# Reordering of the vector engine's rotary-embedding and chunk-selection sequences in the attention stage, with one tensor-engine wait moved into its loop

A Trainium2 kernel in raw Bass, reviewed for correctness before it was run.

## The reference

~~~python
import numpy as np
import jax
import jax.numpy as jnp
def _softmax(x, axis=-1):
    return jax.nn.softmax(x, axis=axis)
def _gelu(x):
    return jax.nn.gelu(x, approximate=True)
def _silu(x):
    return jax.nn.silu(x)
def _sigmoid(x):
    return jax.nn.sigmoid(x)
def _layernorm(x, axis=-1, eps=1e-05):
    m = jnp.mean(x, axis=axis, keepdims=True)
    v = jnp.var(x, axis=axis, keepdims=True)
    return (x - m) / jnp.sqrt(v + eps)
def _scatter_add(tgt, idx, src, axis=0):
    return tgt.at[idx].add(src)
def _segment_sum(src, seg, n):
    return jax.ops.segment_sum(src, seg, n)
kernel_name = 'mk_seq_postln_d2_jaxref_r4_d34d0b'
def setup_inputs(seed: int=0):
    np.random.seed(seed)
    _w = jnp.asarray
    def _L0_attn_setup():
        import jax, jax.numpy as jnp
        import numpy as np
        IN_FEATURES = 1024
        OUT_FEATURES = 1024
        WEIGHT_SPARSITY = 0.9
        key = jax.random.key(seed)
        kx, kw, km, kb = jax.random.split(key, 4)
        x = jax.random.normal(kx, (4, 512, IN_FEATURES), dtype=jnp.float32)
        dense_w = jax.random.normal(kw, (OUT_FEATURES, IN_FEATURES), dtype=jnp.float32)
        mask = jax.random.uniform(km, (OUT_FEATURES, IN_FEATURES)) >= WEIGHT_SPARSITY
        weight = dense_w * mask.astype(jnp.float32)
        bias = jax.random.uniform(kb, (OUT_FEATURES,), dtype=jnp.float32)
        return {'x': x, 'weight': weight, 'bias': bias}
    _L0_attn_in = _L0_attn_setup()
    def _L0_ffn_setup():
        import jax, jax.numpy as jnp
        import numpy as np
        RMS_EPS = 1e-05
        key = jax.random.key(seed)
        k1, k2, k3, k4 = jax.random.split(key, 4)
        B, S, H, I = (1, 512, 1024, 3584)
        x = jax.random.normal(k1, (B, S, H), dtype=jnp.float32)
        ln_w = jnp.ones((H,), dtype=jnp.float32)
        gate_w = jax.random.normal(k2, (I, H), dtype=jnp.float32) * 0.02
        up_w = jax.random.normal(k3, (I, H), dtype=jnp.float32) * 0.02
        down_w = jax.random.normal(k4, (H, I), dtype=jnp.float32) * 0.02
        return {'x': x, 'ln_w': ln_w, 'gate_w': gate_w, 'up_w': up_w, 'down_w': down_w}
    _L0_ffn_in = _L0_ffn_setup()
    def _L1_attn_setup():
        import jax, jax.numpy as jnp
        import numpy as np
        import math
        HIDDEN = 1024
        N_HEADS = 32
        N_KV_HEADS = 8
        HEAD_DIM = HIDDEN // N_HEADS
        GROUPS = N_HEADS // N_KV_HEADS
        ROPE_THETA = 10000.0
        TOKEN_BUDGET = 128
        INIT_BUDGET = 128
        RECENT_BUDGET = 128
        CHUNK = 16
        B, S = (1, 512)
        def _rotate_half(x):
            x1, x2 = jnp.split(x, 2, axis=-1)
            return jnp.concatenate([-x2, x1], axis=-1)
        def _rope(seq_len, dtype):
            inv_freq = 1.0 / ROPE_THETA ** (jnp.arange(0, HEAD_DIM, 2, dtype=jnp.float32) / HEAD_DIM)
            freqs = jnp.arange(seq_len, dtype=jnp.float32)[:, None] * inv_freq[None, :]
            emb = jnp.concatenate([freqs, freqs], axis=-1)
            return (jnp.cos(emb).astype(dtype), jnp.sin(emb).astype(dtype))
        key = jax.random.key(seed)
        ks = jax.random.split(key, 5)
        sc = 0.02
        return {'hidden_states': jax.random.normal(ks[0], (B, S, HIDDEN), dtype=jnp.float32), 'wq': jax.random.normal(ks[1], (N_HEADS * HEAD_DIM, HIDDEN), dtype=jnp.float32) * sc, 'wk': jax.random.normal(ks[2], (N_KV_HEADS * HEAD_DIM, HIDDEN), dtype=jnp.float32) * sc, 'wv': jax.random.normal(ks[3], (N_KV_HEADS * HEAD_DIM, HIDDEN), dtype=jnp.float32) * sc, 'wo': jax.random.normal(ks[4], (HIDDEN, N_HEADS * HEAD_DIM), dtype=jnp.float32) * sc}
    _L1_attn_in = _L1_attn_setup()
    def _L1_ffn_setup():
        import jax, jax.numpy as jnp
        import numpy as np
        NUM_EXPERTS = 8
        RANK = 32
        ALPHA = 16.0
        TOP_K = 2
        TEMPERATURE = 1.0
        GAMMA = 0.5
        SOFT_TOPK_TEMP = 0.5
        N_GRAM = 2
        EPS = 1e-06
        key = jax.random.key(seed)
        ks = jax.random.split(key, 6)
        d_in, d_out = (1024, 1024)
        Bsz, T = (4, 512)
        x = jax.random.normal(ks[0], (Bsz, T, d_in), dtype=jnp.float32)
        W = jax.random.normal(ks[1], (d_out, d_in), dtype=jnp.float32) / np.sqrt(d_in)
        b = jax.random.normal(ks[2], (d_out,), dtype=jnp.float32) * 0.01
        A = jax.random.normal(ks[3], (d_in, RANK), dtype=jnp.float32) / np.sqrt(d_in)
        Bmat = jax.random.normal(ks[4], (RANK, d_out), dtype=jnp.float32) * 0.01
        LiMEs = jax.random.normal(ks[5], (NUM_EXPERTS, RANK), dtype=jnp.float32) * 0.1
        return {'x': x, 'W': W, 'b': b, 'A': A, 'Bmat': Bmat, 'LiMEs': LiMEs}
    _L1_ffn_in = _L1_ffn_setup()
    _d = {'L0_attn_x': _L0_attn_in['x'], 'L0_attn_weight': _L0_attn_in['weight'], 'L0_attn_bias': _L0_attn_in['bias'], 'L0_ffn_ln_w': _L0_ffn_in['ln_w'], 'L0_ffn_gate_w': _L0_ffn_in['gate_w'], 'L0_ffn_up_w': _L0_ffn_in['up_w'], 'L0_ffn_down_w': _L0_ffn_in['down_w'], 'L1_attn_wq': _L1_attn_in['wq'], 'L1_attn_wk': _L1_attn_in['wk'], 'L1_attn_wv': _L1_attn_in['wv'], 'L1_attn_wo': _L1_attn_in['wo'], 'L1_ffn_W': _L1_ffn_in['W'], 'L1_ffn_b': _L1_ffn_in['b'], 'L1_ffn_A': _L1_ffn_in['A'], 'L1_ffn_Bmat': _L1_ffn_in['Bmat'], 'L1_ffn_LiMEs': _L1_ffn_in['LiMEs']}
    _x0 = _d['L0_attn_x']
    _d['L0_attn_x'] = jax.random.normal(jax.random.fold_in(jax.random.key(seed), 1), (4, 512, 1024), dtype=_x0.dtype)
    del _x0
    return _d
def reference(L0_attn_x, L0_attn_weight, L0_attn_bias, L0_ffn_ln_w, L0_ffn_gate_w, L0_ffn_up_w, L0_ffn_down_w, L1_attn_wq, L1_attn_wk, L1_attn_wv, L1_attn_wo, L1_ffn_W, L1_ffn_b, L1_ffn_A, L1_ffn_Bmat, L1_ffn_LiMEs):
    def _L0_attn_ref(x, weight, bias):
        import jax, jax.numpy as jnp
        import numpy as np
        IN_FEATURES = 1024
        OUT_FEATURES = 1024
        WEIGHT_SPARSITY = 0.9
        return jnp.einsum('bsi,oi->bso', x, weight) + bias
    def _L0_ffn_ref(x, ln_w, gate_w, up_w, down_w):
        import jax, jax.numpy as jnp
        import numpy as np
        RMS_EPS = 1e-05
        var = jnp.mean(jnp.square(x), axis=-1, keepdims=True)
        nx = x * jax.lax.rsqrt(var + RMS_EPS) * ln_w
        g = jnp.einsum('bsh,ih->bsi', nx, gate_w)
        u = jnp.einsum('bsh,ih->bsi', nx, up_w)
        return jnp.einsum('bsi,hi->bsh', jax.nn.silu(g) * u, down_w)
    def _L1_attn_ref(hidden_states, wq, wk, wv, wo):
        import jax, jax.numpy as jnp
        import numpy as np
        import math
        HIDDEN = 1024
        N_HEADS = 32
        N_KV_HEADS = 8
        HEAD_DIM = HIDDEN // N_HEADS
        GROUPS = N_HEADS // N_KV_HEADS
        ROPE_THETA = 10000.0
        TOKEN_BUDGET = 128
        INIT_BUDGET = 128
        RECENT_BUDGET = 128
        CHUNK = 16
        B, S = (1, 512)
        def _rotate_half(x):
            x1, x2 = jnp.split(x, 2, axis=-1)
            return jnp.concatenate([-x2, x1], axis=-1)
        def _rope(seq_len, dtype):
            inv_freq = 1.0 / ROPE_THETA ** (jnp.arange(0, HEAD_DIM, 2, dtype=jnp.float32) / HEAD_DIM)
            freqs = jnp.arange(seq_len, dtype=jnp.float32)[:, None] * inv_freq[None, :]
            emb = jnp.concatenate([freqs, freqs], axis=-1)
            return (jnp.cos(emb).astype(dtype), jnp.sin(emb).astype(dtype))
        b, s, _ = hidden_states.shape
        dtype = hidden_states.dtype
        NEG = jnp.finfo(dtype).min
        q = (hidden_states @ wq.T).reshape(b, s, N_HEADS, HEAD_DIM).transpose(0, 2, 1, 3)
        k = (hidden_states @ wk.T).reshape(b, s, N_KV_HEADS, HEAD_DIM).transpose(0, 2, 1, 3)
        v = (hidden_states @ wv.T).reshape(b, s, N_KV_HEADS, HEAD_DIM).transpose(0, 2, 1, 3)
        cos, sin = _rope(s, dtype)
        q = q * cos[None, None] + _rotate_half(q) * sin[None, None]
        k = k * cos[None, None] + _rotate_half(k) * sin[None, None]
        k = jnp.repeat(k, GROUPS, axis=1)
        v = jnp.repeat(v, GROUPS, axis=1)
        scores = jnp.einsum('bhqd,bhkd->bhqk', q, k) / math.sqrt(HEAD_DIM)
        q_pos = jnp.arange(s)[:, None]
        k_pos = jnp.arange(s)[None, :]
        causal = k_pos <= q_pos
        masked = jnp.where(causal[None, None], scores, NEG)
        pad = -s % CHUNK
        padded = jnp.pad(masked, ((0, 0), (0, 0), (0, 0), (0, pad)), constant_values=NEG)
        n_chunks = (s + pad) // CHUNK
        chunk_max = padded.reshape(b, N_HEADS, s, n_chunks, CHUNK).max(axis=-1)
        k_top = min(max(3, TOKEN_BUDGET // CHUNK), n_chunks)
        _, topk_idx = jax.lax.top_k(chunk_max, k_top)
        chunk_mask = jnp.any(topk_idx[..., None] == jnp.arange(n_chunks), axis=-2)
        tok_mask = jnp.repeat(chunk_mask, CHUNK, axis=-1)[..., :s]
        init_mask = k_pos < INIT_BUDGET
        recent_mask = k_pos > q_pos - RECENT_BUDGET
        allowed = causal[None, None] & (tok_mask | init_mask[None, None] | recent_mask[None, None])
        final = jnp.where(allowed, scores, NEG)
        attn = jax.nn.softmax(final, axis=-1)
        out = jnp.einsum('bhqk,bhkd->bhqd', attn, v)
        out = out.transpose(0, 2, 1, 3).reshape(b, s, N_HEADS * HEAD_DIM)
        return out @ wo.T
    def _L1_ffn_ref(x, W, b, A, Bmat, LiMEs):
        import jax, jax.numpy as jnp
        import numpy as np
        NUM_EXPERTS = 8
        RANK = 32
        ALPHA = 16.0
        TOP_K = 2
        TEMPERATURE = 1.0
        GAMMA = 0.5
        SOFT_TOPK_TEMP = 0.5
        N_GRAM = 2
        EPS = 1e-06
        Bsz, T, d_in = x.shape
        E = LiMEs.shape[0]
        scaling = ALPHA / RANK
        H = jnp.einsum('btd,od->bto', x, W) + b
        z = jnp.einsum('btd,dr->btr', x, A)
        anchors = jnp.arange(N_GRAM - 1, T, N_GRAM)
        H_slice = H[:, anchors, :E]
        delta_slice = jnp.einsum('bar,er->bae', z[:, anchors], LiMEs)
        H_scale = jnp.maximum(jnp.max(jnp.abs(H_slice)), EPS)
        d_scale = jnp.maximum(jnp.max(jnp.abs(delta_slice)), EPS)
        logits = ((1.0 - GAMMA) * (H_slice / H_scale) + GAMMA * (delta_slice / d_scale)) / TEMPERATURE
        probs = jax.nn.softmax(logits, axis=-1)
        topk_vals, _ = jax.lax.top_k(probs, TOP_K)
        thresh = topk_vals[..., -1:]
        mask = jax.nn.sigmoid((probs - thresh) / SOFT_TOPK_TEMP)
        weights = probs * mask
        weights = weights / (jnp.sum(weights, axis=-1, keepdims=True) + 1e-09)
        weights_full = jnp.repeat(weights, N_GRAM, axis=1)
        p_mix = jnp.einsum('bte,er->btr', weights_full, LiMEs)
        delta = jnp.einsum('btr,ro->bto', z * p_mix, Bmat) * scaling
        return H + delta
    x = L0_attn_x
    x = _layernorm(x + _L0_attn_ref(x, L0_attn_weight, L0_attn_bias), axis=-1)
    x = _layernorm(x + _L0_ffn_ref(x, L0_ffn_ln_w, L0_ffn_gate_w, L0_ffn_up_w, L0_ffn_down_w), axis=-1)
    x = _layernorm(x + _L1_attn_ref(x, L1_attn_wq, L1_attn_wk, L1_attn_wv, L1_attn_wo), axis=-1)
    x = _layernorm(x + _L1_ffn_ref(x, L1_ffn_W, L1_ffn_b, L1_ffn_A, L1_ffn_Bmat, L1_ffn_LiMEs), axis=-1)
    return x
_drawn_inputs = setup_inputs
def setup_inputs(seed=0):
    import zlib
    import numpy as np
    out = dict(_drawn_inputs(seed))
    spreads = {'L0_ffn_ln_w': (1.0, 0.2)}
    factors = {'L1_attn_wq': 3.063,
     'L1_attn_wk': 3.041,
     'L1_ffn_b': 8.0,
     'L1_ffn_A': 8.0,
     'L1_ffn_Bmat': 8.0,
     'L1_ffn_LiMEs': 8.0}
    for name, (base, spread) in spreads.items():
        noise = np.random.default_rng([zlib.crc32(name.encode()), seed]).standard_normal(out[name].shape)
        drawn = base * np.exp(spread * noise) if base else spread * noise
        out[name] = jnp.asarray(drawn.astype(out[name].dtype))
    for name, factor in factors.items():
        out[name] = (out[name] * factor).astype(out[name].dtype)
    return out
~~~

## The kernel before

This version passed the check below.

Parts that the change does not touch are left out, as marked.

~~~python
from contextlib import ExitStack
import numpy as np
import concourse.bass as bass
from concourse import mybir
P = 128
NB = 4
T = 512
D = 1024
KC = D // P
FF = 3584
G = 4
NG = FF // P // G
NH, NKV, HD = 32, 8, 32
QT = T // P
CHUNK, TOPK = 16, 8
NE, RANK = 8, 32
LN_EPS = 1e-5
SCALE = float(HD) ** -0.5
NEG = -1e38
MARK = 3e38
A_N, B_N, C_N, E_N, F_N = KC, NG * (2 * G + 4), 20, 1, KC
A_W = 0
B_W = A_W + A_N
C_W = B_W + B_N
E_W = C_W + C_N
F_W = E_W + E_N
N_UNITS = F_W + F_N
A_U = 0
B_U = A_U + NB * A_N
C_U = B_U + NB * B_N
E_U = C_U + NB * C_N
F_U = E_U + NB * E_N
RING = 4
B_FREED = NG * KC
B_FV = NB * KC
C_FV = B_FV + NB * B_FREED
F_FV = C_FV + NB * KC
C_FA = 12
EW = RANK + NE
MAXED, SHIFTED, ABOVE, WEIGHED, TURNED_W, MIXED = 4, 11, 23, 30, 32, 34
V_POS = [0, 128, 224, 352]
V_WIN = [V_POS[r] - HD * r for r in range(4)]
V_ROW = 384
ALU = mybir.AluOpType
ACT = mybir.ActivationFunctionType
AX = mybir.AxisListType.X
# ... lines 47 to 49 left out
RMAX = bass.bass_isa.ReduceOp.max
def build(nc, io):
    with ExitStack() as ctx:
        def sb(name, shape, dt=F32):
            return ctx.enter_context(nc.sbuf_tensor(name, shape, dt))
        def sem(name):
            return ctx.enter_context(nc.semaphore(name))
# ... lines 57 to 73 left out
        def place(*tensors):
            with ExitStack() as own:
                return [own.enter_context(nc.sbuf_tensor(n, s, d)) for n, s, d in tensors]
# ... lines 77 to 81 left out
        hs_h, hs_l, h_raw, silu_g, var_x, nx, r_rms = place(
            ("hs_h", [P, 2, G, T], F32R), ("hs_l", [P, 2, G, T], F32R), ("h_raw", [P, 2, T], F32),
            ("silu_g", [P, 2, T], F32), ("var_x", [P, NB, T], F32), ("nx", [P, 2, T], F32),
            ("r_rms", [P, T], F32))
        vp_h, vp_l, kt_h, kt_l, qf, v_f, qs_h, qs_l, rope_a, rope_b, cos_t, sin_t, small = place(
            ("vp_h", [P, QT, V_ROW], F32R), ("vp_l", [P, QT, V_ROW], F32R),
            ("kt_h", [P, 2, T], F32R), ("kt_l", [P, 2, T], F32R), ("qf", [P, KC, T], F32),
            ("v_f", [P, QT, 2 * P], F32), ("qs_h", [P, T], F32R), ("qs_l", [P, T], F32R),
            ("rope_a", [P, T], F32), ("rope_b", [P, T], F32), ("cos_t", [P, T], F32),
            ("sin_t", [P, T], F32), ("small", [P, 768], F32))
        zh, zp, zs_h, zs_l, b_raw, bm_h, bm_l, li, li_t, rt = place(
# ... lines 93 to 99 left out
        pen, rinvs = small[:, 208:464], two(464, P)
        nbias, rsum, rmax = small[:, 720:736], small[:, 736:752], small[:, 752:768]
        banks = ctx.enter_context(nc.psum_tensor("banks", [P, 8, 512], F32))
        ln_bank, o_bank = banks[:, 4, :], banks[:, 6, :]
# ... lines 104 to 135 left out
        h_lo = sem("h_lo")
        rope_st = sem("rope_st")
        roped = sem("roped")
        roped_hi = sem("roped_hi")
        roped_lo = sem("roped_lo")
        vp_zero = sem("vp_zero")
        vp_hi = sem("vp_hi")
        vp_lo = sem("vp_lo")
        scored = sem("scored")
        sel = sem("sel")
# ... lines 146 to 167 left out
        def _(sp):
            def load(u, slot, src):
                sp.dma_start(raw[:, slot, :], io["units"][src]).then_inc(raw_in[slot], 16)
            def pair(u, src):
                for s in range(2):
                    sp.wait_ge(unit_lo, u + s - 1)
                    load(u + s, s, src + s)
            load(0, 0, A_W)
            load(1, 1, A_W + 1)
            for n in range(2, A_N, 2):
                pair(n, A_W + n)
            with sp.Fori(1, NB) as b:
                with sp.Fori(0, A_N // 2) as n:
                    pair(A_U + b * A_N + n * 2, A_W + n * 2)
            for base, count, src in ((B_U, B_N, B_W), (C_U, C_N, C_W)):
                with sp.Fori(0, NB) as b:
                    with sp.Fori(0, count // 2) as n:
                        pair(base + b * count + n * 2, src + n * 2)
            for b in range(NB):
                sp.wait_ge(unit_lo, E_U + b - 1)
# ... lines 188 to 200 left out
        def _(act):
# ... lines 202 to 296 left out
            b_block(NB - 1, False)
            act.dma_start(cos_t[:], io["cos"]).then_inc(rope_in, 16)
            act.dma_start(sin_t[:], io["sin"]).then_inc(rope_in, 16)
            act.wait_ge(vp_zero, 2)
            with act.Fori(0, NB) as b:
                fill(b, lambda k: act.wait_ge(normed, (4 + b) * KC + k + 1))
                uc = C_U + b * C_N
                for n in range(12):
# ... lines 305 to 314 left out
                    if n in (1, 2):
                        act.wait_ge(roped, 10 * b + n)
                        nc.scalar.activation(kt_h[:, n - 1, :], rope_b[:], copy).then_inc(roped_hi, 1)
                    if n == 5:
                        ln_squares(7 + b, (b + 3) % NB)
                    if n == 9:
                        ln_root(7 + b)
                for half in range(2):
                    for r in range(4):
                        nc.scalar.activation(vp_h[:, :, V_POS[r]:V_POS[r] + HD],
                                             v_f[:, :, half * P + r * HD:half * P + r * HD + HD], copy)\
                            .then_inc(vp_hi, 1)
                    with act.Fori(0, 4) as j:
                        a = 8 * b + 4 * half + j
                        act.wait_ge(roped, 10 * b + 3 + 4 * half + j)
                        nc.scalar.activation(qs_h[:], rope_b[:], copy).then_inc(roped_hi, 1)
                        def turned_hi(i):
                            n = P * (i // 4 + 1)
# ... lines 333 to 336 left out
                        for i in range(16):
# ... lines 338 to 341 left out
                            nc.scalar.activation(prob[:, i % 2, 0:n], banks[:, i % 4, 0:n], ACT.Exp,
                                                 bias=nbias[:, i:i + 1], scale=SCALE,
                                                 accum_out=rsum[:, i:i + 1]).then_inc(p_ok, 1)
                            if i >= 1:
                                turned_hi(i - 1)
                        turned_hi(15)
                        act.wait_ge(rinv_t, 4 * a + 4)
                        nc.scalar.activation(rope_a[:], ln_bank, copy).then_inc(r_copied, 1)
                        act.wait_ge(o_ok, a + 1)
                        nc.scalar.activation(xs_h[:, 4 * half + j, :], rope_b[:], copy).then_inc(xs_hi, 1)
                for n in range(12, 20):
                    post(uc + n)
# ... lines 354 to 390 left out
            ln_root(15)
        @block.vector
        def _(dve):
            tt = nc.vector.tensor_tensor
            ts = nc.vector.tensor_scalar
            stt = nc.vector.scalar_tensor_tensor
            sub, add, mul = ALU.subtract, ALU.add, ALU.mult
            def split_unit(u, n):
                dve.wait_ge(unit_hi, u + 1)
# ... lines 400 to 404 left out
            def rms_fill(b):
                dve.wait_ge(rms_root, b + 1)
                nc.vector.reciprocal(r_rms[:], r_rms[:]).then_inc(rms_ok, 1)
                dve.wait_ge(rms_ok, b + 1)
                def lo(k):
                    dve.wait_ge(xs_hi, (4 + b) * KC + k + 1)
                    stt(xs_l[:, k, :], nx[:, k % 2, :], lnw[:, k:k + 1], xs_h[:, k, :].bitcast(F32), mul, sub)\
                        .then_inc(xs_lo, 1)
                for k in range(KC):
                    if k >= 2:
                        dve.wait_ge(xs_lo, (4 + b) * KC + k - 1)
                    tt(nx[:, k % 2, :], x[:, b, k, :], r_rms[:], mul).then_inc(nx_ok, 1)
                    if k >= 1:
                        lo(k - 1)
# ... lines 419 to 438 left out
            def ln_scale(n, p, keep=False):
                dve.wait_ge(sd_ok, n + 1)
                nc.vector.reciprocal(rstd[:], sd[:]).then_inc(rstd_ok, 1)
                dve.wait_ge(rstd_ok, n + 1)
                if keep:
                    tt(var_x[:, p, :], rstd[:], ln_bank, mul).then_inc(ms_half, 1)
                for k in range(KC):
                    tt(x[:, p, k, :], x[:, p, k, :], rstd[:], mul).then_inc(normed, 1)
                if keep:
                    dve.wait_ge(ms_half, n + 1)
                    tt(var_x[:, p, :], var_x[:, p, :], rstd[:], mul).then_inc(ms_ok, 1)
            for n in range(RING):
                split_unit(n, n)
                if n == 0:
                    fill(0, 0)
            dve.wait_ge(consts_in, 160)
            def a_block(b, ln, more):
                for n in range(A_N):
                    if n == A_N - 1:
                        fill(b + 1, b + 1) if more else rms_fill(0)
                    post(A_U + b * A_N + n)
                    xo = x[:, b, n, :]
                    stt(xo, banks[:, n % RING, :], bias0[:, n:n + 1], xo, add, add).then_inc(freed_v, 1)
                    split_unit(A_U + b * A_N + n + RING, n)
                    add_chunk(b, b, n, b * KC + n + 1)
                    if ln and n == 1:
                        ln_centre(b - 1, b - 1)
                    if ln and n == 5:
                        ln_scale(b - 1, b - 1, keep=True)
            a_block(0, False, True)
            with dve.Fori(1, NB - 1) as b:
                a_block(b, True, True)
            a_block(NB - 1, True, False)
            def gate_up(u0, h0, buf, norm_of=None):
                def lo(i):
                    dve.wait_ge(h_hi, h0 + i + 1)
                    tt(hs_l[:, buf, i, :], h_raw[:, i % 2, :], hs_h[:, buf, i, :].bitcast(F32), sub).then_inc(h_lo, 1)
                for i in range(G):
                    post(u0 + 2 * i)
                    split_unit(u0 + 2 * i + RING, 2 * i)
                    post(u0 + 2 * i + 1)
                    dve.wait_ge(silu_ok, h0 + i + 1)
                    tt(h_raw[:, i % 2, :], banks[:, (2 * i + 1) % RING, :], silu_g[:, i % 2, :], mul).then_inc(h_ok, 1)
                    split_unit(u0 + 2 * i + 1 + RING, 2 * i + 1)
                    lo(i)
                    if norm_of is not None and i == 0:
                        ln_centre(*norm_of)
                    if norm_of is not None and i == 2:
                        ln_scale(*norm_of, keep=True)
            def down(b, u0, last=False):
                for q in range(4):
                    post(u0 + q)
                    for o in (2 * q, 2 * q + 1):
                        xo = x[:, b, o, :]
                        tt(xo, banks[:, o % RING, :], xo, add).then_inc(freed_v, 1)
                    split_unit(u0 + q + RING, q)
                    if last:
                        for o in (2 * q, 2 * q + 1):
                            add_chunk(4 + b, b, o, B_FV + (b + 1) * B_FREED - KC + o + 1)
            def b_block(b, more):
                ub, hb = B_U + b * B_N, b * NG * G
                gate_up(ub, hb, 0, norm_of=(3 + b, (b + 3) % NB))
                with dve.Fori(0, NG // 2) as j:
                    gate_up(ub + 8 + j * 24, hb + 4 + j * 8, 1)
                    down(b, ub + 16 + j * 24)
                    gate_up(ub + 20 + j * 24, hb + 8 + j * 8, 0)
                    down(b, ub + 28 + j * 24)
                if more:
                    rms_fill(b + 1)
                down(b, ub + 80, last=True)
            with dve.Fori(0, NB - 1) as b:
                b_block(b, True)
            b_block(NB - 1, False)
            nc.vector.memset(vp_h[:].bitcast(F32), 0.0).then_inc(vp_zero, 1)
            nc.vector.memset(vp_l[:].bitcast(F32), 0.0).then_inc(vp_zero, 1)
            dve.wait_ge(rope_in, 32)
            def rope(b, m, src):
                if not isinstance(m, int) or m >= 1:
                    dve.wait_ge(roped_lo, 10 * b + m)
                nc.vector.stream_shuffle(rope_a[:], src, [(d + HD // 2) % HD for d in range(HD)]).then_inc(rope_st, 1)
                tt(rope_b[:], src, cos_t[:], mul).then_inc(rope_st, 1)
                dve.wait_ge(rope_st, (10 * b + m) * 3 + 1)
                tt(rope_a[:], rope_a[:], sin_t[:], mul).then_inc(rope_st, 1)
                dve.wait_ge(rope_st, (10 * b + m) * 3 + 3)
                tt(rope_b[:], rope_b[:], rope_a[:], add).then_inc(roped, 1)
            def rope_lo(b, m, lo, hi):
                dve.wait_ge(roped_hi, 10 * b + m + 1)
                tt(lo, rope_b[:], hi.bitcast(F32), sub).then_inc(roped_lo, 1)
            with dve.Fori(0, NB) as b:
                fill(8 + 2 * b, b)
                uc = C_U + b * C_N
                for n in range(12):
                    post(uc + n)
                    split_unit(uc + n + RING, n)
                    if n in (1, 2):
                        dve.wait_ge(freed_a, C_FA * b + n)
                        rope(b, n - 1, qf[:, n - 1, :])
                        rope_lo(b, n - 1, kt_l[:, n - 1, :], kt_h[:, n - 1, :])
                    if n == 5:
                        ln_centre(7 + b, (b + 3) % NB)
                    if n == 9:
                        ln_scale(7 + b, (b + 3) % NB)
                dve.wait_ge(freed_a, C_FA * (b + 1))
                for half in range(2):
                    for r in range(4):
                        dve.wait_ge(vp_hi, 8 * b + 4 * half + r + 1)
                        at = slice(V_POS[r], V_POS[r] + HD)
                        tt(vp_l[:, :, at], v_f[:, :, half * P + r * HD:half * P + r * HD + HD],
                           vp_h[:, :, at].bitcast(F32), sub).then_inc(vp_lo, 1)
                    with dve.Fori(0, 4) as j:
                        a = 8 * b + 4 * half + j
                        m = 2 + 4 * half + j
                        dve.wait_ge(xs_lo, (9 + 2 * b) * KC + 4 * half + j)
                        rope(b, m, qf[:, 4 * half + j, :])
                        rope_lo(b, m, qs_l[:], qs_h[:])
                        def choose(i):
                            t = i // 4
                            n = P * (t + 1)
                            s0 = 48 * a + (i if t < 2 else 8 + (i - 8) * 5)
                            dve.wait_ge(scored, 16 * a + i + 1)
                            if t < 2:
                                nc.vector.tensor_reduce(rmax[:, i:i + 1], banks[:, i % 4, 0:n], AX, ALU.max).then_inc(sel, 1)
                                dve.wait_ge(sel, s0 + 1)
                                ts(nbias[:, i:i + 1], rmax[:, i:i + 1], -SCALE, None, mul).then_inc(nb_ok, 1)
                                return
                            nch = n // CHUNK
                            cmax, top8, marked, pen_c = (z[i % 2] for z in (cmaxs, top8s, marks, pens_c))
                            nc.vector.tensor_reduce(cmax[:, 0:nch], banks[:, i % 4, 0:n].rearrange(
                                "p (c k) -> p c k", k=CHUNK), AX, ALU.max).then_inc(sel, 1)
                            dve.wait_ge(sel, s0 + 1)
                            nc.vector.max(top8, cmax[:, 0:nch]).then_inc(sel, 1)
                            dve.wait_ge(sel, s0 + 2)
                            nc.vector.match_replace(marked[:, 0:nch], top8, cmax[:, 0:nch], MARK).then_inc(sel, 1)
                            ts(nbias[:, i:i + 1], top8[:, 0:1], -SCALE, None, mul)
                            dve.wait_ge(sel, s0 + 3)
                            ts(pen_c[:, 0:nch], marked[:, 0:nch], MARK, NEG, ALU.is_lt, mul).then_inc(sel, 1)
                            dve.wait_ge(sel, s0 + 4)
                            dve.wait_ge(nb_ok, 16 * a + i)
                            mid = n - 2 * P
                            c0 = P // CHUNK
                            tt(pen[:, 0:mid].rearrange("p (c k) -> p c k", k=CHUNK),
                               old[:, 2 * P - mid:2 * P].rearrange("p (c k) -> p c k", k=CHUNK),
                               pen_c[:, c0:c0 + mid // CHUNK].unsqueeze(2).broadcast_to([P, mid // CHUNK, CHUNK]),
                               ALU.max).then_inc(sel, 1)
                            dve.wait_ge(sel, s0 + 5)
                            tt(banks[:, i % 4, P:P + mid], banks[:, i % 4, P:P + mid], pen[:, 0:mid], add)\
                                .then_inc(nb_ok, 1)
                        def turned_lo(i):
                            n = P * (i // 4 + 1)
                            dve.wait_ge(pt_hi, 16 * a + i + 1)
                            tt(pt_l[:, i % 2, 0:n], t_bank[i % 2][:, 0:n], pt_h[:, i % 2, 0:n].bitcast(F32), sub)\
                                .then_inc(pt_lo, 1)
                            if i % 4 == 3:
                                nc.vector.reciprocal(rinvs[i // 4 % 2].rearrange("p (r d) -> p r d", d=HD),
                                                     rsum[:, i - 3:i + 1].unsqueeze(2).broadcast_to([P, 4, HD]))\
                                    .then_inc(rinv_ok, 1)
                        choose(0)
                        for i in range(1, 16):
                            choose(i)
                            turned_lo(i - 1)
                        turned_lo(15)
                        dve.wait_ge(pv_ok, 16 * a + 16)
                        dve.wait_ge(r_copied, a + 1)
                        tt(rope_b[:], o_bank, rope_a[:], mul).then_inc(o_ok, 1)
                        dve.wait_ge(xs_hi, (9 + 2 * b) * KC + 4 * half + j + 1)
                        tt(xs_l[:, 4 * half + j, :], rope_b[:], xs_h[:, 4 * half + j, :].bitcast(F32), sub)\
                            .then_inc(xs_lo, 1)
                for n in range(12, 20):
                    post(uc + n)
                    xo = x[:, b, n - 12, :]
                    tt(xo, banks[:, n % RING, :], xo, add).then_inc(freed_v, 1)
                    split_unit(uc + n + RING, n)
                    add_chunk(8 + b, b, n - 12, C_FV + b * KC + n - 12 + 1)
            for b in range(NB):
                fill(16 + b, b)
                post(E_U + b)
                split_unit(E_U + b + RING, b)
                if b == 0:
                    ln_centre(11, NB - 1)
                if b == 1:
                    ln_scale(11, NB - 1)
            dve.wait_ge(bm_hi, 1)
            tt(bm_l[:], b_raw[:], bm_h[:].bitcast(F32), sub).then_inc(bm_lo, 1)
            steps = [0]
            def step(instruction):
                steps[0] += 1
                instruction.then_inc(rtv, 1)
                dve.wait_ge(rtv, steps[0])
            def by8(c):
                return rt[:, c:c + 64].rearrange("p (m e) -> p m e", e=NE)
            def each(c):
                return rt[:, c:c + 8].unsqueeze(2).broadcast_to([P, 8, NE])
            dve.wait_ge(rtp, 1)
            step(nc.vector.tensor_copy(by8(0), ln_bank[:, 0:8 * EW].rearrange("p (m e) -> p m e", e=EW)[:, :, RANK:EW]))
            step(nc.vector.tensor_copy(rt[:, 64:128], banks[:, 5, 0:64]))
            step(nc.vector.tensor_reduce(rt[:, 128:129], rt[:, 0:64], AX, ALU.max, apply_absolute_value=True))
            step(nc.vector.tensor_reduce(rt[:, 129:130], rt[:, 64:128], AX, ALU.max, apply_absolute_value=True))
            dve.wait_ge(rtg, 1)
            step(ts(rt[:, 132:134], rt[:, 130:132], 1e-6, None, ALU.max))
            step(nc.vector.reciprocal(rt[:, 134:136], rt[:, 132:134]))
            step(ts(rt[:, 136:138], rt[:, 134:136], 0.5, None, mul))
            step(ts(rt[:, 192:256], rt[:, 64:128], rt[:, 137:138], None, mul))
            step(stt(rt[:, 192:256], rt[:, 0:64], rt[:, 136:137], rt[:, 192:256], mul, add))
            step(nc.vector.tensor_reduce(rt[:, 384:392], by8(192), AX, ALU.max))
            step(tt(by8(256), by8(192), each(384), sub))
            dve.wait_ge(rta, 1)
            step(nc.vector.tensor_reduce(rt[:, 392:400], by8(320), AX, ALU.add))
            step(nc.vector.reciprocal(rt[:, 400:408], rt[:, 392:400]))
            step(tt(by8(448), by8(320), each(400), mul))
            for m in range(8):
                step(nc.vector.max(rt[:, 512 + 8 * m:520 + 8 * m], rt[:, 448 + 8 * m:456 + 8 * m]))
            step(tt(by8(576), by8(448), by8(512)[:, :, 1:2].broadcast_to([P, 8, NE]), sub))
            dve.wait_ge(rta, 2)
            step(ts(rt[:, 704:768], rt[:, 640:704], 1.0, None, add))
            step(nc.vector.reciprocal(rt[:, 640:704], rt[:, 704:768]))
            step(tt(rt[:, 704:768], rt[:, 640:704], rt[:, 448:512], mul))
            step(nc.vector.tensor_reduce(rt[:, 408:416], by8(704), AX, ALU.add))
            step(ts(rt[:, 416:424], rt[:, 408:416], 1e-9, None, add))
            step(nc.vector.reciprocal(rt[:, 424:432], rt[:, 416:424]))
            step(tt(by8(768), by8(704), each(424), mul))
            dve.wait_ge(rtp, 2)
            step(nc.vector.tensor_copy(rt[0:NE, 1024:1536], banks[0:NE, 5, :]))
            step(nc.vector.tensor_copy(rt[0:NE, 1536:2048], banks[0:NE, 7, :]))
            dve.wait_ge(rtp, 3)
            for m, bank in ((0, 4), (1, 6)):
                half = slice(m * 2 * T, (m + 1) * 2 * T)
                step(stt(zp[:, half].rearrange("p (n a) -> p n a", a=2), zh[0:RANK, half].rearrange("p (n a) -> p n a", a=2),
                         0.5, banks[0:RANK, bank, :].unsqueeze(2).broadcast_to([RANK, T, 2]), mul, mul))
            assert steps[0] == MIXED
            def f_block(b, ln, more):
                fill(20 + b, b)
                dve.wait_ge(zs_hi, b + 1)
                tt(zs_l[:], zp[:, bass.ds(b * T, T)], zs_h[:].bitcast(F32), sub).then_inc(zs_lo, 1)
                for n in range(F_N):
# ... lines 673 to 689 left out
        def _(pe):
# ... lines 691 to 716 left out
                    if not isinstance(b, int) or n >= RING:
                        pe.wait_ge(freed_v, b * A_N + n - RING + 1)
                    product(A_U + b * A_N + n, n, fill=b if n == 0 else None, free=n == A_N - 1)
                    if ln and n == 1:
                        ln_mean(b - 1)
                    if ln and n == 5:
                        ln_var(b - 1)
            a_block(0, False)
            with pe.Fori(1, NB) as b:
                a_block(b, True)
            def gate_up(u0, h0, freed, fill=None, norm=None):
                for n in range(2 * G):
                    if n < RING:
                        pe.wait_ge(freed_v, freed - RING + n + 1)
                        if norm is None:
                            pe.wait_ge(h_ok, h0 - RING // 2 + n // 2 + 1)
                    else:
                        pe.wait_ge(h_ok, h0 + (n - RING) // 2 + 1)
                    product(u0 + n, n, fill=fill if n == 0 else None)
                    if norm is not None and n == 1:
                        ln_mean(norm)
                    if norm is not None and n == 5:
                        ln_var(norm)
            def down(u0, h0, buf, freed, h_before=None):
                pe.wait_ge(h_lo, h0 + G)
                for q in range(4):
                    pe.wait_ge(unit_lo, u0 + q + 1)
                    for oo in range(2):
                        o = 2 * q + oo
                        if o < RING and h_before is not None:
                            pe.wait_ge(h_ok, h_before + G - RING // 2 + o // 2 + 1)
                        else:
                            pe.wait_ge(freed_v, freed - RING + o + 1)
                        for i in range(G):
                            w0 = (oo * G + i) * P
                            for c, (w, hs) in enumerate(((w_h, hs_h), (w_h, hs_l), (w_l, hs_h))):
                                last = mm(banks[:, o % RING, :], w[:, q, w0:w0 + P], hs[:, buf, i, :],
                                          start=(i == 0 and c == 0), stop=(i == G - 1 and c == 2))
                    last.then_inc(unit_done, 1)
            with pe.Fori(0, NB) as b:
                ub, hb, fv = B_U + b * B_N, b * NG * G, B_FV + b * B_FREED
                gate_up(ub, hb, fv, fill=4 + b, norm=3 + b)
                with pe.Fori(0, NG // 2) as j:
                    gate_up(ub + 8 + j * 24, hb + 4 + j * 8, fv + j * 16)
                    down(ub + 16 + j * 24, hb + j * 8, 0, fv + j * 16, h_before=hb + 4 + j * 8)
                    gate_up(ub + 20 + j * 24, hb + 8 + j * 8, fv + j * 16 + 8)
                    down(ub + 28 + j * 24, hb + 4 + j * 8, 1, fv + j * 16 + 8, h_before=hb + 8 + j * 8)
                down(ub + 80, hb + 24, 0, fv + 48)
            pe.wait_ge(rope_in, 32)
            with pe.Fori(0, NB) as b:
                uc = C_U + b * C_N
                for n in range(12):
                    if n < RING:
                        pe.wait_ge(freed_v, C_FV + b * KC + n - RING + 1)
                    else:
                        pe.wait_ge(freed_a, b * C_FA + n - RING + 1)
                    if n not in (2, 3):
                        product(uc + n, n, fill=8 + 2 * b if n == 0 else None)
                    elif n == 3:
                        pe.wait_ge(unit_lo, uc + 4)
                        for t in range(QT):
                            dst = banks[:, 2 + t // 2, t % 2 * 2 * P:(t % 2 + 1) * 2 * P]
                            for k in range(KC):
                                for c, (w, xs) in enumerate(passes):
                                    last = mm(dst, xs[:, k, t * P:(t + 1) * P], w[:, 2:4, k * P:(k + 1) * P],
                                              start=(k == 0 and c == 0), stop=(k == KC - 1 and c == 2))
                        last.then_inc(unit_done, 2)
                    if n == 3:
                        ln_mean(7 + b)
                    if n == 9:
                        ln_var(7 + b)
                pe.wait_ge(freed_a, (b + 1) * C_FA)
                pe.wait_ge(normed, (8 + b) * KC)
                for half in range(2):
                    pe.wait_ge(vp_lo, 8 * b + 4 * half + 4)
                    with pe.Fori(0, 4) as j:
                        a = 8 * b + 4 * half + j
                        pe.wait_ge(roped_lo, 10 * b + 3 + 4 * half + j)
                        def scores(i):
                            t, r = divmod(i, 4)
                            n = P * (t + 1)
                            if i >= 4:
                                pe.wait_ge(p_ok, 16 * a + i - 3)
                            q_at, rows = slice(t * P, n), slice(HD * r, HD * r + HD)
                            for c, (q, k) in enumerate(((qs_h, kt_h), (qs_h, kt_l), (qs_l, kt_h))):
                                mm(banks[:, i % 4, 0:n], q[rows, q_at], k[rows, half, 0:n], start=c == 0, stop=False)
                            mm(banks[:, i % 4, t * P:n], ident_b[:], causal_b[:], start=False, stop=True)\
                                .then_inc(scored, 1)
                        def turn(i):
                            pe.wait_ge(p_ok, 16 * a + i + 1)
                            if i >= 2:
                                pe.wait_ge(pt_lo, 16 * a + i - 1)
                            for kt in range(i // 4 + 1):
                                last = nc.tensor.transpose(t_bank[i % 2][:, kt * P:(kt + 1) * P],
                                                           prob[:, i % 2, kt * P:(kt + 1) * P], ident[:])
                            last.then_inc(turned, 1)
                        def values(i):
                            t, r = divmod(i, 4)
                            pe.wait_ge(pt_lo, 16 * a + i + 1)
                            for kt in range(t + 1):
                                for c, (v, p) in enumerate(((vp_h, pt_h), (vp_h, pt_l), (vp_l, pt_h))):
                                    last = mm(o_bank[:, t * P:(t + 1) * P], v[:, kt, V_WIN[r]:V_WIN[r] + P],
                                              p[:, i % 2, kt * P:(kt + 1) * P],
                                              start=(r == 0 and kt == 0 and c == 0), stop=(r == 3 and kt == t and c == 2))
                            last.then_inc(pv_ok, 1)
                            if r == 3:
                                pe.wait_ge(rinv_ok, 4 * a + t + 1)
                                nc.tensor.transpose(ln_bank[:, t * P:(t + 1) * P], rinvs[t % 2],
                                                    ident[:]).then_inc(rinv_t, 1)
                        for i in range(3):
                            scores(i)
                        for i in range(16):
                            turn(i)
                            if i + 3 < 16:
                                scores(i + 3)
                            if i >= 1:
                                values(i - 1)
                        values(15)
                for n in range(12, 20):
                    if n >= 16:
                        pe.wait_ge(freed_v, C_FV + b * KC + n - 16 + 1)
                    product(uc + n, n, fill=9 + 2 * b if n == 12 else None)
            for b in range(NB):
                pe.wait_ge(freed_v, F_FV - RING + b + 1)
                product(E_U + b, b, fill=16 + b)
                if b == 0:
                    ln_mean(11)
                if b == 1:
                    ln_var(11)
            pe.wait_ge(late_in, 48)
            pe.wait_ge(freed_a, NB * C_FA + NB)
            pe.wait_ge(normed, 12 * KC)
            for m in range(8):
                last_of_pair = zh[:, m * 2 * P:(m + 1) * 2 * P].rearrange("p (n a) -> p n a", a=2)[:, :, 1]
                nc.tensor.transpose(ln_bank[:, m * EW:(m + 1) * EW], last_of_pair[0:EW, :], ident[0:EW, 0:EW])
            for m in range(8):
                last_of_pair = zh[:, m * 2 * P:(m + 1) * 2 * P].rearrange("p (n a) -> p n a", a=2)[:, :, 1]
                last = mm(banks[:, 5, m * NE:(m + 1) * NE], last_of_pair[0:RANK, :], li_t[:], start=True, stop=True)
            last.then_inc(rtp, 1)
            pe.wait_ge(rtv, WEIGHED)
            for m in range(8):
                last = nc.tensor.transpose(banks[0:NE, 5 + m // 4 * 2, m % 4 * P:(m % 4 + 1) * P],
                                           rt[:, 768 + m * NE:768 + (m + 1) * NE], ident[:])
            last.then_inc(rtp, 1)
            pe.wait_ge(rtv, TURNED_W)
            mm(banks[0:RANK, 4, :], li[:], rt[0:NE, 1024:1536], start=True, stop=True)
            mm(banks[0:RANK, 6, :], li[:], rt[0:NE, 1536:2048], start=True, stop=True).then_inc(rtp, 1)
            pe.wait_ge(bm_lo, 1)
            pe.wait_ge(rtv, MIXED)
            def f_block(b, ln):
                for n in range(F_N):
                    pe.wait_ge(freed_v, F_FV + b * F_N + n - RING + 1)
# ... lines 869 to 884 left out
def layout(i):
# ... lines 886 to 894 left out
    units.append(dn[NG - 1])
    wq = i["L1_attn_wq"].reshape(2, 4, 4, HD, D).transpose(0, 2, 1, 3, 4).reshape(D, D)
    wo = i["L1_attn_wo"].reshape(D, 2, 4, 4, HD).transpose(0, 1, 3, 2, 4).reshape(D, D)
    units += [unit_of(i["L1_attn_wk"]), unit_of(i["L1_attn_wv"]), unit_of(wq), unit_of(wo)]
    e = np.zeros((1, P, KC, P), f32)
# ... lines 900 to 903 left out
    assert units.shape == (N_UNITS, P, D)
    inv = (1.0 / f32(10000.0) ** (np.arange(0, HD, 2, dtype=f32) / f32(HD))).astype(f32)
    angle = np.arange(T, dtype=f32)[:, None] * inv[None, :]
    cos, sin = np.cos(angle).astype(f32).T, np.sin(angle).astype(f32).T
# ... lines 908 to 912 left out
    return {
# ... lines 914 to 925 left out
        "cos": np.tile(np.concatenate([cos, cos]), (4, 1)),
        "sin": np.tile(sin, (4, 1)),
# ... lines 928 to 931 left out
def kernel(**inputs):
# ... lines 933 to 936 left out
    io = {name: nc.dram_tensor(f"in_{name}", a.shape, mybir.dt.from_np(a.dtype), kind="ExternalInput").ap()
          for name, a in arrays.items()}
    io["out"] = nc.dram_tensor("out_x", (NB, P, KC, T), F32, kind="ExternalOutput").ap()
# ... lines 940 to 943 left out
~~~

## The change

The change fills the gaps that the vector engine spends waiting on its own semaphores. `rope` now copies the source into `rope_a`, shuffles it in place and overlaps the cosine product with that. In the attention loop, the low-half split of the previous tile's transposed probabilities (`turned_lo(i - 1)`) moves into `choose(i)` between the chunk maximum and the top-8, and the `nbias` product moves ahead of `match_replace`. The tensor engine's `vp_lo` wait moves into the per-head loop.

~~~diff
--- before.py
+++ after.py
@@ -514,11 +514,14 @@
             dve.wait_ge(rope_in, 32)
             def rope(b, m, src):
                 if not isinstance(m, int) or m >= 1:
                     dve.wait_ge(roped_lo, 10 * b + m)
-                nc.vector.stream_shuffle(rope_a[:], src, [(d + HD // 2) % HD for d in range(HD)]).then_inc(rope_st, 1)
-                tt(rope_b[:], src, cos_t[:], mul).then_inc(rope_st, 1)
+                nc.vector.tensor_copy(rope_a[:], src).then_inc(rope_st, 1)
                 dve.wait_ge(rope_st, (10 * b + m) * 3 + 1)
+                tt(rope_b[:], src, cos_t[:], mul)
+                nc.vector.stream_shuffle(rope_a[:], rope_a[:], [(d + HD // 2) % HD for d in range(HD)])\
+                    .then_inc(rope_st, 1)
+                dve.wait_ge(rope_st, (10 * b + m) * 3 + 2)
                 tt(rope_a[:], rope_a[:], sin_t[:], mul).then_inc(rope_st, 1)
                 dve.wait_ge(rope_st, (10 * b + m) * 3 + 3)
                 tt(rope_b[:], rope_b[:], rope_a[:], add).then_inc(roped, 1)
             def rope_lo(b, m, lo, hi):
@@ -565,12 +568,13 @@
                             cmax, top8, marked, pen_c = (z[i % 2] for z in (cmaxs, top8s, marks, pens_c))
                             nc.vector.tensor_reduce(cmax[:, 0:nch], banks[:, i % 4, 0:n].rearrange(
                                 "p (c k) -> p c k", k=CHUNK), AX, ALU.max).then_inc(sel, 1)
                             dve.wait_ge(sel, s0 + 1)
+                            turned_lo(i - 1)
                             nc.vector.max(top8, cmax[:, 0:nch]).then_inc(sel, 1)
                             dve.wait_ge(sel, s0 + 2)
+                            ts(nbias[:, i:i + 1], top8[:, 0:1], -SCALE, None, mul)
                             nc.vector.match_replace(marked[:, 0:nch], top8, cmax[:, 0:nch], MARK).then_inc(sel, 1)
-                            ts(nbias[:, i:i + 1], top8[:, 0:1], -SCALE, None, mul)
                             dve.wait_ge(sel, s0 + 3)
                             ts(pen_c[:, 0:nch], marked[:, 0:nch], MARK, NEG, ALU.is_lt, mul).then_inc(sel, 1)
                             dve.wait_ge(sel, s0 + 4)
                             dve.wait_ge(nb_ok, 16 * a + i)
@@ -594,9 +598,10 @@
                                     .then_inc(rinv_ok, 1)
                         choose(0)
                         for i in range(1, 16):
                             choose(i)
-                            turned_lo(i - 1)
+                            if i < 8:
+                                turned_lo(i - 1)
                         turned_lo(15)
                         dve.wait_ge(pv_ok, 16 * a + 16)
                         dve.wait_ge(r_copied, a + 1)
                         tt(rope_b[:], o_bank, rope_a[:], mul).then_inc(o_ok, 1)
@@ -787,11 +792,11 @@
                         ln_var(7 + b)
                 pe.wait_ge(freed_a, (b + 1) * C_FA)
                 pe.wait_ge(normed, (8 + b) * KC)
                 for half in range(2):
-                    pe.wait_ge(vp_lo, 8 * b + 4 * half + 4)
                     with pe.Fori(0, 4) as j:
                         a = 8 * b + 4 * half + j
+                        pe.wait_ge(vp_lo, 8 * b + 4 * half + 4)
                         pe.wait_ge(roped_lo, 10 * b + 3 + 4 * half + j)
                         def scores(i):
                             t, r = divmod(i, 4)
                             n = P * (t + 1)
~~~

## The check

The check is the build for the chip, then a run in the instruction-level simulator with its race detector on. The run must end, and the outputs must be finite and agree with the reference within bounds. The ways it can end:

A. it passes
B. a data race: two accesses to the same memory (SBUF, PSUM or DRAM) that nothing orders, a PSUM bank conflict among them
C. a semaphore race: a wait that different increments can meet, or an increment or clear that is not ordered with a wait and can change what the wait sees
D. deadlock or hang: instructions wait on each other for ever, whether the build finds the cycle, the simulator stops, or the run times out
E. NaN or inf turns up in an output or on the way
F. wrong values: finite, but they differ from the reference by more than the check allows
G. a read of memory that was never written or still holds another tile's data, or an access out of bounds
H. the build refuses the kernel: no space, an operand or instruction that the hardware rules do not allow, or a check of the builder such as low-precision accumulation
I. the chip stops the program with an error

## The review, before the run

**Least trusted place: `turned_lo(i - 1)` inside `choose(i)`.** It runs for `t >= 2`, that is i = 8 to 15. The call now stands before the last instruction of `choose(i)`, the penalty add into `banks` that ends in `.then_inc(nb_ok, 1)`. In the old order it stood after it.

`turned_lo(i - 1)` opens with a wait that amounts to `pt_hi >= 16 * a + i`. That count comes from ScalarE's `turned_hi(i - 1)`. ScalarE's loop, which the change leaves alone, issues the `ACT.Exp` activation for tile i first and only then `if i >= 1: turned_hi(i - 1)`.

That activation reads `bias=nbias[:, i:i + 1]` and the penalised bank, so it must wait for `nb_ok >= 16 * a + i + 1`. The wait is in the omitted lines, but nothing else could order the two engines in a version that passed.

Numbers for a = 0, at i = 8:
- VectorE has finished `choose(0..7)`, so `nb_ok` = 8, and `turned_lo(0..6)`, so `pt_lo` = 7.
- ScalarE has run exp 0 to 7, so `p_ok` = 8, and `turned_hi(0..6)`, so `pt_hi` = 7. Its next instruction is exp 8, which needs `nb_ok` = 9.
- TensorE issued `scores(8)` after `turn(5)`, so `scored` reaches 9. VectorE runs the chunk-maximum reduction, and its `sel` wait for s0 + 1 = 9 is met.
- VectorE then enters `turned_lo(7)` and waits for `pt_hi` >= 8. Only `turned_hi(7)` gives that, and it stands behind exp 8.
- The increment that takes `nb_ok` to 9 stands behind `turned_lo(7)` in VectorE's stream.
- TensorE gets through `turn(7)`, `scores(10)` and `values(6)`, then stops in `turn(8)` on `p_ok` >= 9.

VectorE waits on ScalarE and ScalarE waits on VectorE. Both streams are in program order; the Trainium skill's page "PSUM — Partial Sum Buffer" calls both queues strict FIFO. No other instruction increments either semaphore. Every head would meet this, and the first one already stops.

**Calls of `turned_lo`.** Indices 0 to 6 come from the loop under `if i < 8`, 7 to 14 from inside `choose`, and 15 from the tail. Each runs once, so the `pt_lo` and `rinv_ok` totals are right. The fault is in order, not in count. The closure resolves, because `turned_lo` is defined before `choose(0)` is called.

**`sel` counts.** Eight tiles with one increment and eight with five give 48 per head, matching `s0 = 48 * a + ...`. Safe.

**`nbias` move.** It reads `top8` after the wait for `s0 + 2`. It has no increment of its own, but `match_replace` and later instructions on the same engine complete after it. The old version relied on the same in-order completion. Safe.

**`rope` counts.** The copy, the shuffle and the sine product each increment `rope_st`, so there are still three per call. The waits +1, +2 and +3 each meet the intended producer.

**`rope` hazards.**
- The Trainium skill's page "VectorE: DVE Perf Modes" says that its drain does not make a same-engine read-after-write safe, so waits are needed, and they are present.
- The shuffle reads `rope_a` after the copy's increment.
- The cosine product has no increment but precedes the shuffle, whose increment is awaited before the final add.
- Earlier readers of `rope_a` and `rope_b` are still fenced by the `roped_lo` and `xs_lo` waits, as before.

**In-place shuffle.** Input and output are the same fp32 columns and the permutation stays within each 32-partition group. Values match the old out-of-place form. There is a small chance that the builder or simulator objects.

**`vp_lo` wait.** The value `8 * b + 4 * half + 4` is the same, now repeated on each of four trips. VectorE reaches it before its own j loop, so it adds no blocking and drops no ordering.

**Shapes, dtypes, memory.** No allocation, access pattern or bank assignment changes.

Chances: A 2%, B 2%, C 1%, D 92%, E 0.5%, F 1%, G 0.5%, H 1%, I 0%.

Forecast: D

## The result

The version deadlocked.

~~~text
DeadlockException: Deadlock detected!
simulate(): machine quiescent with 9 timeline(s) still parked — deadlock:
  core 0 I-10293: parked on DeviceAcquire { device: Engine { engine: Pool, component: WAIT_STAGE }, role: OTHER, parts: DeviceParts { mask: 65535, mode: 0 } }
  core 0 I-10315: parked on SemWait { wait: SyncWait { sync_type: semaphore, id: 115, ant_name: Some("unit_lo"), wait_mode: sem_ge_reg, wait_value: None, wait_reg: Some("SP_tmp_160") }, receive_overhead_ns: 0 }
  core 0 I-2023: parked on SemWait { wait: SyncWait { sync_type: semaphore, id: 149, ant_name: Some("nb_ok"), wait_mode: sem_ge_reg, wait_value: None, wait_reg: Some("Activation_tmp_2020") }, receive_overhead_ns: 4 }
  core 0 I-257: parked on SemWait { wait: SyncWait { sync_type: semaphore, id: 161, ant_name: Some("rtv"), wait_mode: sem_ge_imm, wait_value: Some(4), wait_reg: None }, receive_overhead_ns: 35 }
  core 0 I-4981: parked on SemWait { wait: SyncWait { sync_type: semaphore, id: 152, ant_name: Some("pt_hi"), wait_mode: sem_ge_reg, wait_value: None, wait_reg: Some("DVE_tmp_4963") }, receive_overhead_ns: 7 }
  core 0 I-4982: parked on DeviceAcquire { device: Engine { engine: DVE, component: WAIT_STAGE }, role: OTHER, parts: DeviceParts { mask: 65535, mode: 0 } }
  core 0 I-4983: parked on DeviceAcquire { device: Engine { engine: DVE, component: WAIT_STAGE }, role: OTHER, parts: DeviceParts { mask: 65535, mode: 0 } }
  core 0 I-4985: parked on DeviceAcquire { device: Engine { engine: DVE, component: WAIT_STAGE }, role: OTHER, parts: DeviceParts { mask: 65535, mode: 0 } }
  core 0 I-8747: parked on SemWait { wait: SyncWait { sync_type: semaphore, id: 150, ant_name: Some("p_ok"), wait_mode: sem_ge_reg, wait_value: None, wait_reg: Some("PE_tmp_8744") }, receive_overhead_ns: 12 }
  Core 0: DVE waits for ACT, ACT waits for DVE.
  The program has branches, so an instruction said to be still to come may never run.
  Core 0: DVE is stuck at I-4981 (TensorTensor, kernel.py:593): pt_hi (Sem152) is 7 and must be >= 8. ACT I-1972 (Activation, kernel.py:336) adds 1 on each pass of its loop, and ACT is stuck in that loop at I-2023; 31 more instructions would add to it.
  Core 0: ACT is stuck at I-2023 (EventSemaphore, just before kernel.py:342): nb_ok (Sem149) is 8 and must be >= 9. DVE I-4901 (TensorScalarPtr, kernel.py:565) adds 1 on each pass of its loop, and DVE is stuck in that loop at I-4981; 31 more instructions would add to it.
[cut]
~~~

## The repair

A later version passed the same check. Against the failing version:

~~~diff
--- before.py
+++ after.py
@@ -563,19 +563,19 @@
                                 nc.vector.tensor_reduce(rmax[:, i:i + 1], banks[:, i % 4, 0:n], AX, ALU.max).then_inc(sel, 1)
                                 dve.wait_ge(sel, s0 + 1)
                                 ts(nbias[:, i:i + 1], rmax[:, i:i + 1], -SCALE, None, mul).then_inc(nb_ok, 1)
                                 return
                             nch = n // CHUNK
                             cmax, top8, marked, pen_c = (z[i % 2] for z in (cmaxs, top8s, marks, pens_c))
                             nc.vector.tensor_reduce(cmax[:, 0:nch], banks[:, i % 4, 0:n].rearrange(
                                 "p (c k) -> p c k", k=CHUNK), AX, ALU.max).then_inc(sel, 1)
                             dve.wait_ge(sel, s0 + 1)
-                            turned_lo(i - 1)
+                            turned_lo(i - 2)
                             nc.vector.max(top8, cmax[:, 0:nch]).then_inc(sel, 1)
                             dve.wait_ge(sel, s0 + 2)
                             ts(nbias[:, i:i + 1], top8[:, 0:1], -SCALE, None, mul)
                             nc.vector.match_replace(marked[:, 0:nch], top8, cmax[:, 0:nch], MARK).then_inc(sel, 1)
                             dve.wait_ge(sel, s0 + 3)
                             ts(pen_c[:, 0:nch], marked[:, 0:nch], MARK, NEG, ALU.is_lt, mul).then_inc(sel, 1)
                             dve.wait_ge(sel, s0 + 4)
                             dve.wait_ge(nb_ok, 16 * a + i)
                             mid = n - 2 * P
@@ -590,23 +590,23 @@
                         def turned_lo(i):
                             n = P * (i // 4 + 1)
                             dve.wait_ge(pt_hi, 16 * a + i + 1)
                             tt(pt_l[:, i % 2, 0:n], t_bank[i % 2][:, 0:n], pt_h[:, i % 2, 0:n].bitcast(F32), sub)\
                                 .then_inc(pt_lo, 1)
                             if i % 4 == 3:
                                 nc.vector.reciprocal(rinvs[i // 4 % 2].rearrange("p (r d) -> p r d", d=HD),
                                                      rsum[:, i - 3:i + 1].unsqueeze(2).broadcast_to([P, 4, HD]))\
                                     .then_inc(rinv_ok, 1)
-                        choose(0)
-                        for i in range(1, 16):
+                        for i in range(16):
                             choose(i)
-                            if i < 8:
-                                turned_lo(i - 1)
+                            if 2 <= i < 8:
+                                turned_lo(i - 2)
+                        turned_lo(14)
                         turned_lo(15)
                         dve.wait_ge(pv_ok, 16 * a + 16)
                         dve.wait_ge(r_copied, a + 1)
                         tt(rope_b[:], o_bank, rope_a[:], mul).then_inc(o_ok, 1)
                         dve.wait_ge(xs_hi, (9 + 2 * b) * KC + 4 * half + j + 1)
                         tt(xs_l[:, 4 * half + j, :], rope_b[:], xs_h[:, 4 * half + j, :].bitcast(F32), sub)\
                             .then_inc(xs_lo, 1)
                 for n in range(12, 20):
                     post(uc + n)
@@ -784,23 +784,23 @@
                             for k in range(KC):
                                 for c, (w, xs) in enumerate(passes):
                                     last = mm(dst, xs[:, k, t * P:(t + 1) * P], w[:, 2:4, k * P:(k + 1) * P],
                                               start=(k == 0 and c == 0), stop=(k == KC - 1 and c == 2))
                         last.then_inc(unit_done, 2)
                     if n == 3:
                         ln_mean(7 + b)
                     if n == 9:
                         ln_var(7 + b)
-                pe.wait_ge(freed_a, (b + 1) * C_FA)
-                pe.wait_ge(normed, (8 + b) * KC)
                 for half in range(2):
                     with pe.Fori(0, 4) as j:
                         a = 8 * b + 4 * half + j
+                        pe.wait_ge(freed_a, (b + 1) * C_FA)
+                        pe.wait_ge(normed, (8 + b) * KC)
                         pe.wait_ge(vp_lo, 8 * b + 4 * half + 4)
                         pe.wait_ge(roped_lo, 10 * b + 3 + 4 * half + j)
                         def scores(i):
                             t, r = divmod(i, 4)
                             n = P * (t + 1)
                             if i >= 4:
                                 pe.wait_ge(p_ok, 16 * a + i - 3)
                             q_at, rows = slice(t * P, n), slice(HD * r, HD * r + HD)
                             for c, (q, k) in enumerate(((qs_h, kt_h), (qs_h, kt_l), (qs_l, kt_h))):
@@ -828,20 +828,21 @@
                                 pe.wait_ge(rinv_ok, 4 * a + t + 1)
                                 nc.tensor.transpose(ln_bank[:, t * P:(t + 1) * P], rinvs[t % 2],
                                                     ident[:]).then_inc(rinv_t, 1)
                         for i in range(3):
                             scores(i)
                         for i in range(16):
                             turn(i)
                             if i + 3 < 16:
                                 scores(i + 3)
-                            if i >= 1:
-                                values(i - 1)
+                            if i >= 2:
+                                values(i - 2)
+                        values(14)
                         values(15)
                 for n in range(12, 20):
                     if n >= 16:
                         pe.wait_ge(freed_v, C_FV + b * KC + n - 16 + 1)
                     product(uc + n, n, fill=9 + 2 * b if n == 12 else None)
             for b in range(NB):
                 pe.wait_ge(freed_v, F_FV - RING + b + 1)
                 product(E_U + b, b, fill=16 + b)
                 if b == 0:
~~~

## Which parts matter

Each of these was run through the same check:

- the repair without its part at lines 793 to 794 (from `pe.wait_ge(freed_a, (b + 1) * C_FA)`) of the failing version: passed the check
- the repair without its part at lines 798 to 798 (from `pe.wait_ge(vp_lo, 8 * b + 4 * half + 4)`) of the failing version: passed the check
- the repair without its part at lines 837 to 838 (from `if i >= 1:`) of the failing version: passed the check
- only the part of the repair at lines 572 to 572 (from `turned_lo(i - 1)`) of the failing version: failed with a data race ("RaceCondition: Single-core race (core 0) / WRITE(pt_l) without proper synchronization with prior op READ(pt_l) which is PE instruction #9267, but this WRITE is only synchronized with PE instructions through #9249. / Prior Instruction I-8739 :  PE Matmult out=[dt.float32@banks_set+3200:[[4096, 128], [1, 128]]] in=[dt.float32r@pt_l_set:[[1024, 128], [1, 128]], dt.float32r@vp_h_set+160:[[1536, 128], [1, 128]]] start_tensor_calc=False stop_tensor_calc=False tile_size=(128, 128) tile_position=(0, 0) ")
- the repair without its part at lines 599 to 603 (from `choose(0)`) of the failing version: failed with a data race ("RaceCondition: Single-core race (core 0) / READ(pt_h) without proper synchronization with prior op WRITE(pt_h) which is Activation instruction #829, but this READ is only synchronized with Activation instructions through #828. / Prior Instruction I-2083 : ACT Activation wait:S[pv_ok]>=R[Activation_tmp_2052] out=[dt.float32r@pt_h_set:[[1024, 128], [1, 512]]] in=[dt.float32@banks_set+2560:[[4096, 128], [1, 512]], 0, 1, 0] func=ActivationFunctionType.Copy  update:S[pt_hi]++1")
- only the part of the repair at lines 599 to 603 (from `choose(0)`) of the failing version: deadlocked, as before

## Why

**The fault.** The cause is `turned_lo(i - 1)` inside `choose(i)`, on VectorE, for i = 8 to 15. In code order it stands after the chunk maximum and its `sel` wait. It stands before the penalty add into `banks` that ends `choose(i)` with `.then_inc(nb_ok, 1)`.

On VectorE, then, the wait comes first and the increment others need comes after it. `turned_lo(i - 1)` opens with `dve.wait_ge(pt_hi, 16 * a + i + 1)`, which for its argument i - 1 is `16 * a + i`.

On ScalarE, the wait for `nb_ok` stands before the `ACT.Exp` activation of tile i, and `turned_hi(i - 1)` stands after that activation. `turned_hi` is what increments `pt_hi`.

Each engine therefore holds its increment behind its own wait. `turned_lo(i - 1)` needs `turned_hi(i - 1)`, which is behind exp i. Exp i needs the `nb_ok` increment, which is behind `turned_lo(i - 1)`.

**The numbers.** The tool shows `pt_hi (Sem152) is 7 and must be >= 8`. With i from 0 to 15, `16 * a + i + 1 = 8` has one solution, a = 0 and i = 7. So VectorE stands in `turned_lo(7)`, called from `choose(8)` of the first trip (a = 0).

ScalarE stands just before kernel.py:342 with `nb_ok (Sem149) is 8 and must be >= 9`, which is exp 8 of the same trip. The tool states the cycle: `DVE waits for ACT, ACT waits for DVE.` The other parked items, such as TensorE on `p_ok`, follow from it. The `t < 2` tiles escaped because their `turned_lo(i - 1)` ran after `choose(i)` had returned.

**What repairs it.** `turned_lo(i - 2)` in `choose(i)` removes the cycle. At i = 8 it needs `pt_hi` >= 7, given by `turned_hi(6)`. That stands behind exp 7, whose `nb_ok` increment VectorE issued in `choose(7)`.

The rewritten outer loop (lines 599 to 603) is the other half. It runs `turned_lo` 0 to 5 from the loop, 6 to 13 from `choose`, and 14 and 15 at the tail, each once. With only the outer loop changed, the run deadlocked as before.

With line 572 alone, the old loop still runs 0 to 6, so `turned_lo(6)` runs twice and `turned_lo(14)` never. The total of `pt_lo` stays 16, so the count does not fall short. The tool reports a race on `pt_l` instead.

The matmul it names writes `banks_set+3200`, which is bank 6, column 128, so t = 1. It reads `vp_h_set+160`, which is `V_WIN[2]`, so r = 2. That is `values(6)`, overtaken by the second `turned_lo(6)`.

With the rest of the repair but the old loop, the race is on `pt_h`. The write is 512 columns in slot 0. `values(14)` waits for `pt_lo` >= 15. The duplicate lets `turned_lo(13)` supply that count, and `turned_lo(13)` itself waited only for `pt_hi` >= 14. `turned_hi(14)` is therefore unordered with the read. Earlier `values` calls are covered by the `p_ok` wait in the `turn` before them.

This is a cure: the wait now names an event that can happen before it, and the calls and counts again match tile for tile.

**What has nothing to do with it.** Leaving out lines 793 to 794, 798, or 837 to 838 one at a time still passed. So neither the moved `freed_a` and `normed` waits nor the later `values(i - 2)` on TensorE is needed on its own for the cure. The `rope` rewrite, the `nbias` move and the `vp_lo` move of the failing version all stay in the passing one.

**Not settled.** Lines 572 and 599 to 603 together, without the other three parts, were not run.

## On a chip

The chip would hang as well: each engine waits for an increment that stands behind the other engine's wait. This rests on the code and on the Trainium skill's page "PSUM — Partial Sum Buffer", which calls the VectorE and ScalarE queues strict FIFO; no chip run is shown.

## The review in hindsight

The review named the cause and the letter. The deciding step was to place the moved call against the increment it now precedes: "The increment that takes `nb_ok` to 9 stands behind `turned_lo(7)` in VectorE's stream." It then found the matching order on ScalarE: "Only `turned_hi(7)` gives that, and it stands behind exp 8."

Its numbers came out exactly: `pt_hi` 7 against 8 and `nb_ok` 8 against 9, in the trip a = 0, which the review calls the first head (a trip handles four heads, one for each r). The ScalarE wait on `nb_ok` lay in omitted lines. The review marked it as inferred from the read of `nbias`, and the tool confirmed it just before kernel.py:342.

It also separated order from count ("The fault is in order, not in count"). The `rope`, in-place shuffle, `nbias` and `vp_lo` items it went through are all kept in the version that passed.

## What to carry to other kernels

When work that contains a wait is moved earlier in an engine's stream to fill a gap, list every increment it now stands in front of, and check whether the awaited event needs one of them. In a software pipeline this sets a least number of tiles that the moved step must lag: here one tile deadlocked, and two passed once the calls were recounted. After changing the lag, recount which tile each call handles, and not only the semaphore total. A version with one tile done twice and another never still has 16 increments in a trip, and it raced.
